# A change to a kernel

A Trainium2 kernel in raw Bass. Each change is traced through the code before it is run; then its result is given, and at the end why.

## The inputs

From the reference program:

~~~python
kernel_name = 'mk_decoder_preln_d1_seqx_r4_3a53ca'
~~~

The reference program's inputs, by name, type and shape:

~~~text
x: float32 [2, 1024, 256]
ctx_1024: float32 [2, 154, 256]
mask_BxS2_ik1: int32 [2, 154]
mask_1xSxS2_ik1: int32 [1, 1024, 154]
L0_attn_ln1_w: float32 [256]
L0_attn_ln1_b: float32 [256]
L0_attn_ln2_w: float32 [256]
L0_attn_ln2_b: float32 [256]
L0_attn_in_proj_w: float32 [1160, 256]
L0_attn_conv_w: float32 [640, 4]
L0_attn_conv_b: float32 [640]
L0_attn_dt_bias: float32 [8]
L0_attn_A_log: float32 [8]
L0_attn_D_param: float32 [8]
L0_attn_norm_w: float32 [512]
L0_attn_out_proj_w: float32 [256, 512]
L0_attn_fc_w: float32 [1024, 256]
L0_attn_fc_b: float32 [1024]
L0_attn_proj_w: float32 [256, 1024]
L0_attn_proj_b: float32 [256]
L0_xattn_Wq: float32 [256, 256]
L0_xattn_bq: float32 [256]
L0_xattn_Wk: float32 [256, 256]
L0_xattn_bk: float32 [256]
L0_xattn_Wv: float32 [256, 256]
L0_xattn_bv: float32 [256]
L0_xattn_Wo: float32 [256, 256]
L0_xattn_bo: float32 [256]
L0_ffn_Wg: float32 [256, 12]
L0_ffn_Wup: float32 [12, 256, 1024]
L0_ffn_bup: float32 [12, 1024]
L0_ffn_Wdown: float32 [12, 1024, 256]
L0_ffn_bdown: float32 [12, 256]
~~~

## The kernel

This version passes the check below. Parts that the changes do not touch are left out, as marked.

~~~python
TW = 128
def build(nc, t):
    import concourse.bass as bass
    from concourse import mybir
    from concourse.alu_op_type import AluOpType as ALU
    from contextlib import ExitStack, contextmanager
    F32, U32, I32 = mybir.dt.float32, mybir.dt.uint32, mybir.dt.int32
    ACT = mybir.ActivationFunctionType
    AX = mybir.AxisListType.X
    ds = bass.ds
    P = 128
    B, L, D = t["x"].shape
    NT = B * L // P
    TG = 4
    NG = NT // TG
    GPB = NG // B
    GW = TG * P
    KB = D // P
    DI = t["out_proj"].shape[0]
    IB = DI // P
    NH = 8
    HD = DI // NH
    NS = 64
    TAPS = 4
    XB = IB + 2
    F = t["fc"].shape[1]
    FB = F // P
    AH, DK = 16, 16
    S2 = t["ctxT"].shape[2]
    KT = S2 // 2
    E, _, H = t["Wup"].shape
    HB = H // P
    NTOK = B * L
    SUB = TW // P
    ROWS = NTOK + TW
    MT = 80
    RW = D + 1 + E
    EPS = 1e-5
    NEG = -3.4028234663852886e38
    with ExitStack() as ctx:
        def sb(name, shape, dt=F32):
            return ctx.enter_context(nc.sbuf_tensor(name, shape, dt))
        def sem(name):
            return ctx.enter_context(nc.semaphore(name))
        ps = ctx.enter_context(nc.psum_tensor("ps", [P, 8, 512], F32))
        X = sb("X", [P, NT, D])
        HR = sb("HR", [P, NT, D])
        consts = sb("consts", [P, 4, P])
        ident, upto, after, ones = (consts[:, i, :] for i in range(4))
# ... lines 50 to 53 left out
        rowv = sb("rowv", [P, t["rows"].shape[0]])
        r1 = sb("r1", [P, 4096])
        r2 = sb("r2", [P, 4096])
        EP = t["in_proj"].shape[1]
# ... lines 58 to 64 left out
        wq, wk, wv, wo = (sb(n, [P, KB, D]) for n in ("wq", "wk", "wv", "wo"))
        ctxT = sb("ctxT", [P, KB, B * S2])
        kbd = sb("kbd", [P, KB, B, 8 * S2])
        vone = sb("vone", [P, 2, B, AH, DK + 1])
        qmask_i = sb("qmask_i", [P, L // P, S2], I32)
        qmask = qmask_i[:, :, :].bitcast(F32)
        kmask_i = sb("kmask_i", [P, B, S2], I32)
        kmask = kmask_i[:, :, :].bitcast(F32)
        wg = sb("wg", [P, KB, E])
        bdn = sb("bdn", [E, D])
        CO = {"ln1w": 0, "ln1b": 2, "ln2w": 4, "ln2b": 6, "fcb": 8, "bq": 16, "bk": 18, "normw": 20,
              "convw": 24, "convb": 24 + XB * TAPS}
        RO = {"dtb": 0, "alog": 8, "dpar": 16, "projb": 16 + DI, "bo": 16 + DI + D, "bv": 16 + DI + 2 * D, "tri": 16 + DI + 3 * D,
              "tstart": 16 + DI + 3 * D + E * E}
        slots = nc.dram_tensor("slots", [E * ROWS, RW], F32, kind="Internal").ap()
        def col(name, i):
            return colv[:, CO[name] + i:CO[name] + i + 1]
        st = sb("st", [P, NT, 6])
        mean = sb("mean", [P, NT])
        var = sb("var", [P, NT])
        std = sb("std", [P, NT])
        rstd = sb("rstd", [P, NT])
# ... lines 87 to 89 left out
        nrm = sb("nrm", [P, TG, D])
        nT = sb("nT", [P, KB, GW])
# ... lines 92 to 98 left out
        SCR = 11136
        scr = sb("scr", [P, SCR])
        at = [0]
        def cut(n):
            at[0] += n
            assert at[0] <= SCR, at
            return scr[:, at[0] - n:at[0]]
# ... lines 106 to 118 left out
        qT = cut(KB * GW).rearrange("p (k n) -> p k n", k=KB)
        sc = [cut(4 * S2).rearrange("p (h n) -> p h n", h=4) for _ in range(2)]
        pr = [cut(4 * S2).rearrange("p (h n) -> p h n", h=4) for _ in range(2)]
        pT = [cut(8 * P).rearrange("p (h n) -> p h n", h=8) for _ in range(2)]
        cx = cut(D)
        cxT = cut(KB * P).rearrange("p (k n) -> p k n", k=KB)
        yT = sb("yT", [P, IB, P])
        sq = sb("sq", [P, DI])
        mk = [sb(f"mk{i}", [P, S2]) for i in range(2)]
        kTs = sb("kTs", [P, B * S2])
        small = {n: sb("s_" + n, [P, TG, NH]) for n in
                 ("raw", "abs", "e", "w", "lw", "wm", "eq", "den", "q", "dt", "a")}
# ... lines 131 to 136 left out
        smx = [sb(f"smx{i}", [P, 4]) for i in range(2)]
        rsum = sb("rsum", [P, AH])
# ... lines 139 to 177 left out
        dve_pad, pool_pad, act_pad, pe_pad, sp_pad = (sem(n) for n in ("dve_pad", "pool_pad", "act_pad", "pe_pad", "sp_pad"))
        dve_names = ("ln_var n_ready nT_ready dt_abs dt_w a_ready conv_done xdt_ready gm_ready w_ready y1_ready "
                     "state_ready yg_ready rms_var h_done wout_ready "
                     "b_var b_n b_nT b_res "
                     "k_flat kv_ready c_var c_n c_q c_sc pT_hi cx_ready c_out c_max "
                     "d_var d_n d_nT d_lg d_shift sel_ready pos_ready cw_ready cwT_ready d_bias tab_ready xT_ready meta_ready y_ready aneg_in").split()
        pe_names = ("nT_ps dt_ps x_ps z_ps c_ps xT_ps bg_ps seg_ps off_ps st_ps y_ps yT_ps op_ps "
                    "b_nT_ps b_up_ps b_dn_ps k_ps v_ps c_nT_ps q_ps sc_ps pT_ps ctx_ps cxT_ps co_ps "
                    "d_nT_ps lg_ps pos_ps cwT_ps db_ps t_ps u_ps dn_ps").split()
        act_names = ("ln_std dt_e dt_lw x_ev x_act z_act c_exp xs_ready e_ready ss_ready rms_std yT_ready "
                     "b_std b_gel c_std p_ready pT_lo cxT_ready d_std d_exp d_gel aneg_exp").split()
        pool_names = "aU_ready xsD_ready xw_ready sdec_ready y1d_ready b_x c_sub rows_gone y_gone".split()
        S = {n: sem(n) for n in dve_names + pe_names + act_names + pool_names}
        def bank(i, n=512):
            return ps[:, i, 0:n]
        def heads(ap):
            return ap.rearrange("p (h n) -> p h n", h=NH)
        def over(ap, n):
            return ap.unsqueeze(2).to_broadcast([ap.shape[0], ap.shape[1], n])
        @contextmanager
        def batch_groups(eng):
            with eng.Fori(0, B) as b:
                with eng.Fori(0, GPB) as gi:
                    yield b, gi, eng.snap(b * GPB + gi)
        def load_expert(eng, e, s):
            for dst, src in ((wup[s], t["Wup"].rearrange("e (k p) f -> e p k f", p=P)),
                             (wdn[s], t["Wdown"].rearrange("e (k p) d -> e p k d", p=P)),
                             (bup[s][:, :], t["bup"])):
                eng.dma_start(dst, src[ds(e, 1)].squeeze(0)).then_inc(exp_in[s], 16)
        block = ctx.enter_context(nc.Block())
        @block.sync
        def _(sp):
# ... lines 210 to 229 left out
            assert len(att) == 9
            sp.wait_ge(S["h_done"], NT + 1)
            sp.wait_ge(S["b_dn_ps"], NT + 1)
            load_expert(sp, 0, 0)
            acc = t["out"].rearrange("(t p) d -> p t d", p=P)
# ... lines 235 to 245 left out
            def read_tile(k):
                at_row = sp.value_load(tiletab[0:1, ds(k, 1)], min_val=0, max_val=E * ROWS - TW)
                sp.wait_ge(S["t_ps"], k + 1)
                sp.wait_ge(S["meta_ready"], k + 1)
                sp.sem_inc(sp_pad, 1)
                sp.dma_start(xt, slots[ds(at_row, TW), :].rearrange("(r p) n -> p r n", p=P)).then_inc(xt_in, 16)
            def feed(e, s, another):
                first = sp.value_load(tab[0:1, ds(E + e, 1)], min_val=0, max_val=60)
                tiles = sp.value_load(tab[0:1, ds(e, 1)], min_val=1, max_val=NTOK // TW)
                read_tile(first + 1)
                if another:
                    sp.wait_ge(S["dn_ps"], first * SUB + 1)
                    sp.sem_inc(sp_pad, 1)
                    load_expert(sp, e + 1, 1 - s)
                with sp.Fori(1, tiles) as j:
                    read_tile(sp.snap(first + j) + 1)
# ... lines 262 to 268 left out
        def _(dve):
            n = [0]
            def c(ins):
                n[0] += 1
                ins.then_inc(dve_step, 1)
            def f():
                dve.wait_ge(dve_step, n[0])
            def restart():
                if n[0]:
                    f()
                dve.sem_clear(dve_step)
                n[0] = 0
            TT, TS, STT = dve.tensor_tensor, dve.tensor_scalar, dve.scalar_tensor_tensor
            def moments(a, m):
                s = slice(a, a + m)
                c(TT(la[:, s], st[:, s, 1], st[:, s, 4], ALU.add))
                c(TT(lb[:, s], st[:, s, 1], st[:, s, 4], ALU.subtract))
                c(TT(lc[:, s], st[:, s, 2], st[:, s, 5], ALU.add))
                f()
                c(TS(mean[:, s], la[:, s], 0.5, None, ALU.mult))
                c(STT(var[:, s], lb[:, s], 0.25, lb[:, s], ALU.mult, ALU.mult))
                c(TS(lc[:, s], lc[:, s], 1.0 / D, EPS, ALU.mult, ALU.add))
                f()
                return TT(var[:, s], lc[:, s], var[:, s], ALU.add)
# ... lines 293 to 385 left out
                    def before(j):
                        s = j % 2
                        i = TG * g + j
                        dve.wait_ge(S["xs_ready"], i + 1 + 1)
                        TT(heads(xdt[s]), heads(xs[s]), over(small["dt"][:, j, :], HD), ALU.mult).then_inc(S["xdt_ready"], 1)
                        dve.wait_ge(S["bg_ps"], i + 1 + 1)
                        c(dve.tensor_copy(bst[s], ps[:, 5, 0:NS]))
                        TT(gm[s], ps[:, 5, P:2 * P], upto, ALU.mult).then_inc(S["gm_ready"], 1)
# ... lines 394 to 429 left out
            with dve.Fori(0, NG) as g:
# ... lines 431 to 433 left out
                f()
                moments(0, TG).then_inc(S["b_var"], 1)
                dve.wait_ge(S["b_std"], g + 1 + 1)
                c(dve.reciprocal(rstd[:, 0:TG], std[:, 0:TG]))
                f()
                dve.wait_ge(S["b_nT_ps"], KB * g + 1)
                for j in range(TG):
                    i = TG * g + j
                    ins = TS(nrm[:, j, :], HR[:, ds(i, 1), :].squeeze(1), mean[:, j:j + 1], rstd[:, j:j + 1],
                             ALU.subtract, ALU.mult)
                    c(ins) if j < TG - 1 else ins.then_inc(S["b_n"], 1)
                for k in range(KB):
                    dve.wait_ge(S["b_nT_ps"], KB * g + k + 1 + 1)
                    TS(nT[:, k, :], bank(k), col("ln2w", k), col("ln2b", k), ALU.mult, ALU.add).then_inc(S["b_nT"], 1)
                for j in range(TG):
                    i = TG * g + j
                    hr = HR[:, ds(i, 1), :].squeeze(1)
                    dve.wait_ge(S["b_dn_ps"], i + 1 + 1)
                    c(TT(hr, hr, ps[:, 6 + j % 2, 0:D], ALU.add))
                    f()
                    TT(hr, hr, rowv[:, RO["projb"]:RO["projb"] + D], ALU.add).then_inc(S["b_res"], 1)
                restart()
            dve.wait_ge(att_in, 9 * 16)
            for k in range(KB):
                dve.wait_ge(S["k_ps"], k + 1 + 1)
                c(TS(kTs[:, :], ps[:, k, 0:B * S2], col("bk", k), None, ALU.add))
                f()
# ... lines 461 to 466 left out
            for kt in range(2):
                for b in range(B):
                    u = kt * B + b
                    dve.wait_ge(S["v_ps"], u + 1 + 1)
                    c(TT(vone[0:KT, kt, b, :, 0:DK], ps[0:KT, 2 + u, 0:D].rearrange("p (h n) -> p h n", h=AH),
                         rowv[0:KT, RO["bv"]:RO["bv"] + D].rearrange("p (h n) -> p h n", h=AH), ALU.add))
            c(TS(qmask, qmask_i[:, :, :], 1, NEG, ALU.is_equal, ALU.mult))
            TS(kmask, kmask_i[:, :, :], 1, NEG, ALU.is_equal, ALU.mult).then_inc(S["kv_ready"], 1)
            restart()
            dve.wait_ge(S["b_x"], NT + 1)
            with batch_groups(dve) as (b, gi, g):
                for j in range(TG):
                    i = TG * g + j
                    c(dve.bn_stats(st[:, j, :], X[:, ds(i, 1), :].squeeze(1)))
                f()
                moments(0, TG).then_inc(S["c_var"], 1)
                dve.wait_ge(S["c_std"], g + 1 + 1)
                c(dve.reciprocal(rstd[:, 0:TG], std[:, 0:TG]))
                f()
                dve.wait_ge(S["c_nT_ps"], KB * g + 1)
                for j in range(TG):
                    i = TG * g + j
                    ins = TS(nrm[:, j, :], X[:, ds(i, 1), :].squeeze(1), mean[:, j:j + 1], rstd[:, j:j + 1],
                             ALU.subtract, ALU.mult)
                    c(ins) if j < TG - 1 else ins.then_inc(S["c_n"], 1)
                for k in range(KB):
                    dve.wait_ge(S["c_nT_ps"], KB * g + k + 1 + 1)
                    ins = dve.tensor_copy(nT[:, k, :], bank(k))
                    ins.then_inc(S["c_q"], 1)
                for k in range(KB):
                    dve.wait_ge(S["q_ps"], KB * g + k + 1 + 1)
                    TS(qT[:, k, :], bank(2 + k), col("bq", k), 1.0 / DK ** 0.5, ALU.add, ALU.mult).then_inc(S["c_q"], 1)
                def scores(u):
                    s = u % 2
                    j = u // 4
                    i = TG * g + j
                    if u % 4 == 0:
                        c(TT(mk[j % 2][:, :], qmask[:, ds(gi * TG + j, 1), :].squeeze(1),
                             kmask[:, ds(b, 1), :].squeeze(1), ALU.min))
                        f()
                    dve.wait_ge(S["sc_ps"], 16 * g + u + 1 + 1)
                    TT(sc[s].rearrange("p (c h) n -> p c h n", c=2),
                       ps[:, 2 + 2 * s:4 + 2 * s, 0:2 * S2].rearrange("p c (h n) -> p c h n", h=2),
                       mk[j % 2][:, :].unsqueeze(1).unsqueeze(1).to_broadcast([P, 2, 2, S2]), ALU.add).then_inc(S["c_sc"], 1)
                    dve.wait_ge(S["c_sc"], 16 * g + u + 1 + 1)
                    dve.tensor_reduce(smx[s][:, :], sc[s], AX, ALU.max).then_inc(S["c_max"], 1)
                def turned(u):
                    s = u % 2
                    dve.wait_ge(S["pT_ps"], 16 * g + u + 1 + 1)
                    dve.tensor_copy(pT[s][0:KT, 4:8, :], ps[0:KT, 7, :].rearrange("p (h n) -> p h n", h=4)).then_inc(S["pT_hi"], 1)
                def normalise(j):
                    i = TG * g + j
                    dve.wait_ge(S["ctx_ps"], i + 1 + 1)
                    acc = ps[:, 1, 0:AH * (DK + 1)].rearrange("p (h n) -> p h n", h=AH)
                    c(dve.reciprocal(rsum[:, :], acc[:, :, DK]))
                    f()
                    TT(cx.rearrange("p (h n) -> p h n", h=AH), acc[:, :, 0:DK], over(rsum[:, :], DK), ALU.mult).then_inc(S["cx_ready"], 1)
                def output(j):
                    i = TG * g + j
                    xr = X[:, ds(i, 1), :].squeeze(1)
                    dve.wait_ge(S["co_ps"], i + 1 + 1)
                    c(TT(xr, xr, ps[:, 0, D:2 * D], ALU.add))
                    f()
                    TT(xr, xr, rowv[:, RO["bo"]:RO["bo"] + D], ALU.add).then_inc(S["c_out"], 1)
                scores(0)
                for u in range(16):
                    if u + 1 < 16:
                        scores(u + 1)
                    turned(u)
                    if u % 4 == 3:
                        normalise(u // 4)
                        output(u // 4)
                dve.wait_ge(S["c_out"], TG * g + TG + 1)
                dve.sem_inc(dve_pad, 1)
                restart()
            c(dve.memset(padrow, 0.0))
            f()
            c(dve.tensor_copy(padrow[:, D:D + 1], tokid[:, NT:NT + 1]))
            c(dve.tensor_copy(run, rowv[:, RO["tstart"]:RO["tstart"] + E]))
            restart()
            with dve.Fori(0, NG) as g:
# ... lines 548 to 550 left out
                f()
                moments(0, TG).then_inc(S["d_var"], 1)
                dve.wait_ge(S["d_std"], g + 1 + 1)
                c(dve.reciprocal(rstd[:, 0:TG], std[:, 0:TG]))
                f()
# ... lines 556 to 558 left out
                for j in range(TG):
                    i = TG * g + j
                    ins = TS(rowx[:, j, 0:D], X[:, ds(i, 1), :].squeeze(1), mean[:, j:j + 1], rstd[:, j:j + 1],
                             ALU.subtract, ALU.mult)
                    c(ins) if j < TG - 1 else ins.then_inc(S["d_n"], 1)
                for k in range(KB):
                    dve.wait_ge(S["d_nT_ps"], KB * g + k + 1 + 1)
                    dve.tensor_copy(nT[:, k, :], bank(k)).then_inc(S["d_nT"], 1)
                dve.wait_ge(S["lg_ps"], g + 1 + 1)
                dve.tensor_copy(lg, ps[:, 2, 0:TG * E].rearrange("p (j e) -> p j e", j=TG)).then_inc(S["d_lg"], 1)
# ... lines 569 to 573 left out
                for j in range(TG):
                    c(dve.max_index(tix[:, j, :], top[:, j, :], lg[:, j, :]))
                TT(tsh, top[:, :, 0:3], top[:, :, 0:1].to_broadcast([P, TG, 3]), ALU.subtract).then_inc(S["d_shift"], 1)
                f()
                c(dve.tensor_copy(tixf, tix))
# ... lines 579 to 584 left out
                TT(sel, sel, oh[:, :, 2, :], ALU.add).then_inc(S["sel_ready"], 1)
                dve.wait_ge(S["d_exp"], g + 1 + 1)
                c(dve.tensor_reduce(tsum, tex, AX, ALU.add))
                f()
# ... lines 589 to 619 left out
            NK = NTOK // TW
# ... lines 621 to 655 left out
            def take_rows(k):
                dve.wait_ge(S["t_ps"], k + 1 + 1)
                dve.tensor_copy(xT, ps[:, 0, 0:KB * TW].rearrange("p (k n) -> p k n", k=KB)).then_inc(S["xT_ready"], 1)
            def take_meta(k):
                dve.tensor_copy(meta, xt[:, :, D:RW]).then_inc(S["meta_ready"], 1)
# ... lines 661 to 680 left out
        def _(act):
            A = act.activation
# ... lines 683 to 690 left out
            with act.Fori(0, NG) as g:
# ... lines 692 to 696 left out
                for k in range(XB):
                    pp = P if k < IB else NS
                    act.wait_ge(S["x_ps"], XB * g + k + 1 + 1)
                    A(pre[0:pp, k, TAPS - 1:TAPS - 1 + GW], ps[0:pp, k % 2, :], ACT.Copy).then_inc(S["x_ev"], 1)
                for j in range(TG):
                    act.wait_ge(S["z_ps"], TG * g + j + 1 + 1)
                    A(zs[:, j, :], bank(j % 2), ACT.Silu).then_inc(S["z_act"], 1)
                for k in range(XB):
                    pp = P if k < IB else NS
# ... lines 706 to 708 left out
                act.wait_ge(S["c_ps"], g + 1 + 1)
                A(cexp[:, :, :, :].rearrange("p a j h -> p (a j h)"), bank(7, 3 * TG * NH), ACT.Exp).then_inc(S["c_exp"], 1)
                def before(j):
                    s = j % 2
                    i = TG * g + j
                    act.wait_ge(S["xT_ps"], i + 1 + 1)
                    A(xs[s], bank(4), ACT.Copy).then_inc(S["xs_ready"], 1)
                    act.wait_ge(S["seg_ps"], i + 1 + 1)
                    A(wgt[s].rearrange("p (c h) n -> p c (h n)", c=2), ps[:, 2:4, :], ACT.Exp).then_inc(S["e_ready"], 1)
                def after_(j):
                    i = TG * g + j
                    act.wait_ge(S["yg_ready"], i + 1 + 1)
                    act.wait_ge(S["ss_ready"], i + 1)
                    A(sq[:, :], ygat[:, j, :], ACT.Square, accum_out=ss[:, j:j + 1]).then_inc(S["ss_ready"], 1)
# ... lines 723 to 727 left out
                act.wait_ge(S["rms_var"], g + 1 + 1)
                A(sstd[:, :], sv[:, :], ACT.Sqrt).then_inc(S["rms_std"], 1)
                for j in range(TG):
                    i = TG * g + j
                    act.wait_ge(S["yT_ps"], i + 1 + 1)
                    A(yT[:, :, :].rearrange("p k n -> p (k n)"), bank(1 + 6 * (j % 2)), ACT.Copy).then_inc(S["yT_ready"], 1)
            with act.Fori(0, NG) as g:
                act.wait_ge(S["b_var"], g + 1 + 1)
                A(std[:, 0:TG], var[:, 0:TG], ACT.Sqrt).then_inc(S["b_std"], 1)
                act.wait_ge(S["b_dn_ps"], TG * g + 1)
                for m in range(FB):
                    act.wait_ge(S["b_up_ps"], FB * g + m + 1 + 1)
                    A(gT[:, m, :], bank(2 + m % 4), ACT.Gelu, bias=col("fcb", m)).then_inc(S["b_gel"], 1)
            with act.Fori(0, NG) as g:
                act.wait_ge(S["c_var"], g + 1 + 1)
                A(std[:, 0:TG], var[:, 0:TG], ACT.Sqrt).then_inc(S["c_std"], 1)
                for u in range(16):
                    s = u % 2
                    act.wait_ge(S["c_sub"], 16 * g + u + 1 + 1)
                    A(pr[s], sc[s], ACT.Exp).then_inc(S["p_ready"], 1)
                    act.wait_ge(S["pT_ps"], 16 * g + u + 1 + 1)
                    A(pT[s][0:KT, 0:4, :].rearrange("p h n -> p (h n)"), ps[0:KT, 6, :], ACT.Copy).then_inc(S["pT_lo"], 1)
                    if u % 4 == 3:
                        i = TG * g + u // 4
                        act.wait_ge(S["cxT_ps"], i + 1 + 1)
                        A(cxT.rearrange("p k n -> p (k n)"), ps[:, 0, 0:D], ACT.Copy).then_inc(S["cxT_ready"], 1)
            with act.Fori(0, NG) as g:
                act.wait_ge(S["d_var"], g + 1 + 1)
                A(std[:, 0:TG], var[:, 0:TG], ACT.Sqrt).then_inc(S["d_std"], 1)
                act.wait_ge(S["d_shift"], g + 1 + 1)
                A(tex[:, :, :], tsh[:, :, :], ACT.Exp).then_inc(S["d_exp"], 1)
            act.wait_ge(S["tab_ready"], 1 + 1)
            def hidden(e, s, ep):
                first = act.value_load(tab[0:1, ds(E + e, 1)], min_val=0, max_val=60)
                tiles = act.value_load(tab[0:1, ds(e, 1)], min_val=1, max_val=NTOK // TW)
                act.wait_ge(exp_in[s], 3 * 16 * ep + 3 * 16)
                act.sem_inc(act_pad, 1)
                with act.Fori(0, tiles) as j:
                    k = act.snap(first + j)
                    act.wait_ge(S["dn_ps"], SUB * k + 1)
                    for m in range(HB):
                        act.wait_ge(S["u_ps"], HB * k + m + 1 + 1)
                        A(eT[:, m, :], bank(2 + m % 4, TW), ACT.Gelu, bias=bup[s][:, m:m + 1]).then_inc(S["d_gel"], 1)
            with act.Fori(0, E // 2) as ep:
                for s in range(2):
                    hidden(act.snap(2 * ep + s), s, ep)
        @block.gpsimd
        def _(pool):
            TT = pool.tensor_tensor
            for name in pool_names:
                pool.sem_inc(S[name], 1)
            with batch_groups(pool) as (b, _, g):
                def before(j):
# ... lines 781 to 784 left out
                    pool.wait_ge(S["seg_ps"], i + 1)
                    TT(aU, upto.unsqueeze(1).to_broadcast([P, NH, P]), over(small["a"][:, j, :], P), ALU.mult).then_inc(S["aU_ready"], 1)
                    pool.wait_ge(S["xs_ready"], i + 1 + 1)
                    TT(xsD[s], xs[s], rowv[:, RO["dpar"]:RO["dpar"] + DI], ALU.mult).then_inc(S["xsD_ready"], 1)
                    if j == 0:
                        pool.wait_ge(S["c_exp"], g + 1 + 1)
                    pool.wait_ge(S["xdt_ready"], i + 1 + 1)
                    TT(heads(xw[s]), heads(xdt[s]), over(cexp[:, 1, j, :], HD), ALU.mult).then_inc(S["xw_ready"], 1)
                def main(j):
                    s = j % 2
                    i = TG * g + j
                    pool.wait_ge(S["state_ready"], i + b + 1 + 1)
                    pool.wait_ge(S["off_ps"], i + 1 + 1)
                    TT(heads(sdec[0:NS, :]), heads(state[0:NS, :]), over(cexp[0:NS, 2, j, :], HD), ALU.mult).then_inc(S["sdec_ready"], 1)
                    pool.wait_ge(S["y1_ready"], i + 1 + 1)
                    pool.wait_ge(S["xsD_ready"], i + 1 + 1)
                    TT(y1, y1, xsD[s], ALU.add).then_inc(S["y1d_ready"], 1)
# ... lines 802 to 842 left out
        def _(pe):
# ... lines 844 to 847 left out
            def turn_group(ready, done, g, src=nrm):
                pe.wait_ge(S[ready], g + 1 + 1)
                for k in range(KB):
                    for j in range(TG):
                        ins = pe.transpose(ps[:, k, j * P:(j + 1) * P], src[:, j, k * P:(k + 1) * P], ident)
                    ins.then_inc(S[done], 1)
# ... lines 854 to 937 left out
            pe.wait_ge(mlp_in, 2 * 16)
            pe.wait_ge(S["h_done"], NT + 1)
            with pe.Fori(0, NG) as g:
                turn_group("b_n", "b_nT_ps", g)
                pe.wait_ge(S["b_nT"], KB * g + KB + 1)
                for m in range(FB):
                    pe.wait_ge(S["b_gel"], FB * g + max(m - 3, 0) + 1)
                    for k in range(KB):
                        ins = mm(bank(2 + m % 4), wfc[:, k, m * P:(m + 1) * P], nT[:, k, :], start=(k == 0), stop=(k == KB - 1))
                    ins.then_inc(S["b_up_ps"], 1)
                pe.wait_ge(S["b_gel"], FB * g + FB + 1)
                for j in range(TG):
                    i = TG * g + j
                    pe.wait_ge(S["b_res"], TG * g + max(j - 1, 0) + 1)
                    for m in range(FB):
                        ins = mm(ps[:, 6 + j % 2, 0:D], gT[:, m, j * P:(j + 1) * P], wproj[:, m, :], start=(m == 0), stop=(m == FB - 1))
                    ins.then_inc(S["b_dn_ps"], 1)
            pe.wait_ge(att_in, 9 * 16)
            pe.wait_ge(S["b_nT"], KB * NG + 1)
            for m in range(KB):
                for k in range(KB):
                    ins = mm(ps[:, m, 0:B * S2], wk[:, k, m * P:(m + 1) * P], ctxT[:, k, :], start=(k == 0), stop=(k == KB - 1))
                ins.then_inc(S["k_ps"], 1)
            for kt in range(2):
                for b in range(B):
                    for k in range(KB):
                        c0 = b * S2 + kt * KT
                        ins = mm(ps[0:KT, 2 + kt * B + b, 0:D], ctxT[:, k, c0:c0 + KT], wv[:, k, :], start=(k == 0), stop=(k == KB - 1))
                    ins.then_inc(S["v_ps"], 1)
            pe.wait_ge(S["kv_ready"], 1 + 1)
            with pe.Fori(0, B) as b:
                with pe.Fori(0, GPB) as gi:
                    g = pe.snap(b * GPB + gi)
                    pe.wait_ge(S["c_out"], TG * g + 1)
                    turn_group("c_n", "c_nT_ps", g)
                    for m in range(KB):
                        pe.wait_ge(S["c_q"], 2 * KB * g + KB + 1)
                        for k in range(KB):
                            ins = mm(bank(2 + m), wq[:, k, m * P:(m + 1) * P], nT[:, k, :], start=(k == 0), stop=(k == KB - 1))
                        ins.then_inc(S["q_ps"], 1)
                    pe.wait_ge(S["c_q"], 2 * KB * g + 2 * KB + 1)
                    def scores(u):
                        s, j, k, q = u % 2, u // 4, u % 4 // 2, u % 2
                        pe.wait_ge(S["c_sc"], 16 * g + max(u - 1, 0) + 1)
                        for r in range(2):
                            c0 = (4 * q + 2 * r) * S2
                            ins = mm(ps[:, 2 + 2 * s + r, 0:2 * S2], qT[:, k, j * P:(j + 1) * P],
                                     kbd[:, k, ds(b, 1), c0:c0 + 2 * S2].squeeze(1), start=True, stop=True)
                        ins.then_inc(S["sc_ps"], 1)
                    def values(u):
                        s, j, q = u % 2, u // 4, u % 4
                        pe.wait_ge(S["p_ready"], 16 * g + u + 1 + 1)
                        pe.wait_ge(S["pT_lo"], 16 * g + u + 1)
                        pe.wait_ge(S["pT_hi"], 16 * g + u + 1)
                        for h in range(4):
                            for kt in range(2):
                                w = 2 * h + kt
                                ins = pe.transpose(ps[0:KT, 6 + w // 4, (w % 4) * P:(w % 4 + 1) * P],
                                                   pr[s][:, h, kt * KT:(kt + 1) * KT], ident)
                        ins.then_inc(S["pT_ps"], 1)
                        pe.wait_ge(S["pT_lo"], 16 * g + u + 1 + 1)
                        pe.wait_ge(S["pT_hi"], 16 * g + u + 1 + 1)
                        if q == 0:
                            pe.wait_ge(S["cx_ready"], TG * g + j + 1)
                        for h in range(4):
                            hh = 4 * q + h
                            for kt in range(2):
                                ins = mm(ps[:, 1, hh * (DK + 1):(hh + 1) * (DK + 1)], pT[s][0:KT, 2 * h + kt, :],
                                         vone[0:KT, kt, ds(b, 1), hh, :].squeeze(1), start=(kt == 0), stop=(kt == 1))
                        if q == 3:
                            ins.then_inc(S["ctx_ps"], 1)
                    def output(j):
                        i = TG * g + j
                        pe.wait_ge(S["cx_ready"], i + 1 + 1)
                        pe.wait_ge(S["c_out"], i + 1)
                        for k in range(KB):
                            ins = pe.transpose(ps[:, 0, k * P:(k + 1) * P], cx[:, k * P:(k + 1) * P], ident)
                        ins.then_inc(S["cxT_ps"], 1)
                        pe.wait_ge(S["cxT_ready"], i + 1 + 1)
                        for k in range(KB):
                            ins = mm(ps[:, 0, D:2 * D], cxT[:, k, :], wo[:, k, :], start=(k == 0), stop=(k == KB - 1))
                        ins.then_inc(S["co_ps"], 1)
                    scores(0)
                    for u in range(16):
                        if u + 1 < 16:
                            scores(u + 1)
                        values(u)
                        if u % 4 == 3:
                            output(u // 4)
            pe.wait_ge(S["c_out"], NT + 1)
            with pe.Fori(0, NG) as g:
                turn_group("d_n", "d_nT_ps", g, rowx)
# ... lines 1030 to 1045 left out
                for j in range(TG):
                    pe.wait_ge(S["d_bias"], TG * g + max(j - 1, 0) + 1)
                    mm(ps[:, 5 + j % 2, 0:D], cwT[:, j, :], bdn[:, :], start=True, stop=True).then_inc(S["db_ps"], 1)
            def turn_tile(k):
                pe.wait_ge(xt_in, 16 * (k + 1))
                pe.wait_ge(S["xT_ready"], k + 1)
                for m in range(KB):
                    for r in range(SUB):
                        ins = pe.transpose(ps[:, 0, m * TW + r * P:m * TW + (r + 1) * P], xt[:, r, m * P:(m + 1) * P], ident)
                ins.then_inc(S["t_ps"], 1)
            pe.wait_ge(S["d_bias"], NT + 1)
            pe.wait_ge(S["tab_ready"], 1 + 1)
            turn_tile(0)
# ... lines 1059 to 1082 left out
def kernel(**inputs):
# ... lines 1084 to 1091 left out
    P = 128
    idx = np.arange(P)
    def cols(v):
        return v.reshape(-1, P).T
    def halves(v):
        out = np.zeros((P, v.shape[1]), v.dtype)
        out[:v.shape[0]] = v
        return out
# ... lines 1100 to 1128 left out
    t = {k: nc.dram_tensor("in_" + k, v.shape, mybir.dt.from_np(v.dtype), kind="ExternalInput").ap()
         for k, v in arrays.items()}
    t["out"] = nc.dram_tensor("out_x", (2048 + P, 256), mybir.dt.float32, kind="ExternalOutput").ap()
# ... lines 1132 to 1135 left out
~~~

## The check

Each version is built for the chip and then run in the instruction-level simulator with its race detector on. The run must end, and the outputs must be finite and agree with the reference within bounds. A version can fail by a data race, a semaphore race, a deadlock, NaN or inf, wrong values, a read of memory that it has not written, or a refusal by the build. The simulator fills memory that was never written with NaN and refuses most reads of bytes that still belong to an earlier tile.

## Change 1, to the kernel above

~~~diff
--- before.py
+++ after.py
@@ -124,7 +124,7 @@
         cxT = cut(KB * P).rearrange("p (k n) -> p k n", k=KB)
         yT = sb("yT", [P, IB, P])
         sq = sb("sq", [P, DI])
-        mk = [sb(f"mk{i}", [P, S2]) for i in range(2)]
+        mk = sb("mk", [P, S2])
         kTs = sb("kTs", [P, B * S2])
         small = {n: sb("s_" + n, [P, TG, NH]) for n in
                  ("raw", "abs", "e", "w", "lw", "wm", "eq", "den", "q", "dt", "a")}
@@ -179,13 +179,13 @@
         dve_names = ("ln_var n_ready nT_ready dt_abs dt_w a_ready conv_done xdt_ready gm_ready w_ready y1_ready "
                      "state_ready yg_ready rms_var h_done wout_ready "
                      "b_var b_n b_nT b_res "
-                     "k_flat kv_ready c_var c_n c_q c_sc pT_hi cx_ready c_out c_max "
+                     "kv_ready c_var c_n c_nT c_q c_sc cx_ready c_out c_max "
                      "d_var d_n d_nT d_lg d_shift sel_ready pos_ready cw_ready cwT_ready d_bias tab_ready xT_ready meta_ready y_ready aneg_in").split()
         pe_names = ("nT_ps dt_ps x_ps z_ps c_ps xT_ps bg_ps seg_ps off_ps st_ps y_ps yT_ps op_ps "
-                    "b_nT_ps b_up_ps b_dn_ps k_ps v_ps c_nT_ps q_ps sc_ps pT_ps ctx_ps cxT_ps co_ps "
+                    "b_nT_ps b_up_ps b_dn_ps k_ps v_ps c_nT_ps q_ps sc_ps pT_ps val_ps ctx_ps cxT_ps co_ps "
                     "d_nT_ps lg_ps pos_ps cwT_ps db_ps t_ps u_ps dn_ps").split()
         act_names = ("ln_std dt_e dt_lw x_ev x_act z_act c_exp xs_ready e_ready ss_ready rms_std yT_ready "
-                     "b_std b_gel c_std p_ready pT_lo cxT_ready d_std d_exp d_gel aneg_exp").split()
+                     "b_std b_gel c_std p_ready pT_ready cxT_ready d_std d_exp d_gel aneg_exp").split()
         pool_names = "aU_ready xsD_ready xw_ready sdec_ready y1d_ready b_x c_sub rows_gone y_gone".split()
         S = {n: sem(n) for n in dve_names + pe_names + act_names + pool_names}
         def bank(i, n=512):
@@ -473,72 +473,98 @@
             c(TS(qmask, qmask_i[:, :, :], 1, NEG, ALU.is_equal, ALU.mult))
             TS(kmask, kmask_i[:, :, :], 1, NEG, ALU.is_equal, ALU.mult).then_inc(S["kv_ready"], 1)
             restart()
-            dve.wait_ge(S["b_x"], NT + 1)
-            with batch_groups(dve) as (b, gi, g):
-                for j in range(TG):
-                    i = TG * g + j
-                    c(dve.bn_stats(st[:, j, :], X[:, ds(i, 1), :].squeeze(1)))
-                f()
-                moments(0, TG).then_inc(S["c_var"], 1)
-                dve.wait_ge(S["c_std"], g + 1 + 1)
-                c(dve.reciprocal(rstd[:, 0:TG], std[:, 0:TG]))
-                f()
+            with dve.Fori(0, NG) as g:
+                dve.wait_ge(S["b_x"], TG * g + TG + 1)
+                dve.sem_inc(dve_pad, 1)
+                for j in range(TG):
+                    c(dve.bn_stats(st[:, ds(TG * g + j, 1), :].squeeze(1), X[:, ds(TG * g + j, 1), :].squeeze(1)))
+                restart()
+            moments(0, NT).then_inc(S["c_var"], 1)
+            dve.wait_ge(S["c_std"], 1 + 1)
+            c(dve.reciprocal(rstd[:, :], std[:, :]))
+            f()
+            def att_norm(g, j):
+                i = TG * g + j
                 dve.wait_ge(S["c_nT_ps"], KB * g + 1)
-                for j in range(TG):
-                    i = TG * g + j
-                    ins = TS(nrm[:, j, :], X[:, ds(i, 1), :].squeeze(1), mean[:, j:j + 1], rstd[:, j:j + 1],
-                             ALU.subtract, ALU.mult)
-                    c(ins) if j < TG - 1 else ins.then_inc(S["c_n"], 1)
-                for k in range(KB):
-                    dve.wait_ge(S["c_nT_ps"], KB * g + k + 1 + 1)
-                    ins = dve.tensor_copy(nT[:, k, :], bank(k))
-                    ins.then_inc(S["c_q"], 1)
+                ins = TS(nrm[:, j, :], X[:, ds(i, 1), :].squeeze(1), mean[:, ds(i, 1)], rstd[:, ds(i, 1)],
+                         ALU.subtract, ALU.mult)
+                c(ins) if j < TG - 1 else ins.then_inc(S["c_n"], 1)
+            def att_turned(g, k):
+                dve.wait_ge(S["c_nT_ps"], KB * g + k + 1 + 1)
+                dve.tensor_copy(nT[:, k, :], bank(0)).then_inc(S["c_nT"], 1)
+            def att_query(g):
                 for k in range(KB):
                     dve.wait_ge(S["q_ps"], KB * g + k + 1 + 1)
                     TS(qT[:, k, :], bank(2 + k), col("bq", k), 1.0 / DK ** 0.5, ALU.add, ALU.mult).then_inc(S["c_q"], 1)
-                def scores(u):
-                    s = u % 2
-                    j = u // 4
-                    i = TG * g + j
-                    if u % 4 == 0:
-                        c(TT(mk[j % 2][:, :], qmask[:, ds(gi * TG + j, 1), :].squeeze(1),
-                             kmask[:, ds(b, 1), :].squeeze(1), ALU.min))
-                        f()
-                    dve.wait_ge(S["sc_ps"], 16 * g + u + 1 + 1)
-                    TT(sc[s].rearrange("p (c h) n -> p c h n", c=2),
-                       ps[:, 2 + 2 * s:4 + 2 * s, 0:2 * S2].rearrange("p c (h n) -> p c h n", h=2),
-                       mk[j % 2][:, :].unsqueeze(1).unsqueeze(1).to_broadcast([P, 2, 2, S2]), ALU.add).then_inc(S["c_sc"], 1)
-                    dve.wait_ge(S["c_sc"], 16 * g + u + 1 + 1)
-                    dve.tensor_reduce(smx[s][:, :], sc[s], AX, ALU.max).then_inc(S["c_max"], 1)
-                def turned(u):
-                    s = u % 2
-                    dve.wait_ge(S["pT_ps"], 16 * g + u + 1 + 1)
-                    dve.tensor_copy(pT[s][0:KT, 4:8, :], ps[0:KT, 7, :].rearrange("p (h n) -> p h n", h=4)).then_inc(S["pT_hi"], 1)
-                def normalise(j):
-                    i = TG * g + j
-                    dve.wait_ge(S["ctx_ps"], i + 1 + 1)
-                    acc = ps[:, 1, 0:AH * (DK + 1)].rearrange("p (h n) -> p h n", h=AH)
-                    c(dve.reciprocal(rsum[:, :], acc[:, :, DK]))
-                    f()
-                    TT(cx.rearrange("p (h n) -> p h n", h=AH), acc[:, :, 0:DK], over(rsum[:, :], DK), ALU.mult).then_inc(S["cx_ready"], 1)
-                def output(j):
-                    i = TG * g + j
-                    xr = X[:, ds(i, 1), :].squeeze(1)
-                    dve.wait_ge(S["co_ps"], i + 1 + 1)
-                    c(TT(xr, xr, ps[:, 0, D:2 * D], ALU.add))
-                    f()
-                    TT(xr, xr, rowv[:, RO["bo"]:RO["bo"] + D], ALU.add).then_inc(S["c_out"], 1)
-                scores(0)
+            def att_scores(g, u):
+                s = u % 2
+                if u % 4 == 0:
+                    c(TT(mk[:, :], qmask[:, ds((g % GPB) * TG + u // 4, 1), :].squeeze(1),
+                         kmask[:, ds(g // GPB, 1), :].squeeze(1), ALU.min))
+                    f()
+                dve.wait_ge(S["sc_ps"], 16 * g + u + 1 + 1)
+                if not (first_group(g) and u < 2):
+                    dve.wait_ge(S["p_ready"], 16 * g + u - 1 + 1)
+                TT(sc[s].rearrange("p (c h) n -> p c h n", c=2),
+                   ps[:, 2 + 2 * s:4 + 2 * s, 0:2 * S2].rearrange("p c (h n) -> p c h n", h=2),
+                   mk[:, :].unsqueeze(1).unsqueeze(1).to_broadcast([P, 2, 2, S2]), ALU.add).then_inc(S["c_sc"], 1)
+                dve.wait_ge(S["c_sc"], 16 * g + u + 1 + 1)
+                dve.sem_inc(dve_pad, 1)
+                dve.tensor_reduce(smx[s][:, :], sc[s], AX, ALU.max).then_inc(S["c_max"], 1)
+            def first_group(g):
+                return isinstance(g, int) and g == 0
+            def att_normalise(g, j):
+                dve.wait_ge(S["ctx_ps"], TG * g + j + 1 + 1)
+                dve.sem_inc(dve_pad, 1)
+                acc = ps[:, 1, 0:AH * (DK + 1)].rearrange("p (h n) -> p h n", h=AH)
+                c(dve.reciprocal(rsum[:, :], acc[:, :, DK]))
+                f()
+                TT(cx.rearrange("p (h n) -> p h n", h=AH), acc[:, :, 0:DK], over(rsum[:, :], DK), ALU.mult).then_inc(S["cx_ready"], 1)
+            def att_output(g, j):
+                i = TG * g + j
+                xr = X[:, ds(i, 1), :].squeeze(1)
+                dve.wait_ge(S["co_ps"], i + 1 + 1)
+                c(TT(xr, xr, ps[:, 0, D:2 * D], ALU.add))
+                f()
+                TT(xr, xr, rowv[:, RO["bo"]:RO["bo"] + D], ALU.add).then_inc(S["c_out"], 1)
+            def att_group(g, following):
                 for u in range(16):
-                    if u + 1 < 16:
-                        scores(u + 1)
-                    turned(u)
-                    if u % 4 == 3:
-                        normalise(u // 4)
-                        output(u // 4)
+                    if u % 4 == 1 and u > 4:
+                        att_normalise(g, u // 4 - 1)
+                    if following is not None:
+                        if u < 2:
+                            att_norm(following, 2 * u)
+                            att_norm(following, 2 * u + 1)
+                        if u == 4:
+                            att_turned(following, 0)
+                        if u == 9:
+                            att_turned(following, 1)
+                        if u == 14:
+                            att_query(following)
+                    if u % 4 == 3 and u > 4:
+                        att_output(g, u // 4 - 1)
+                    if u < 14:
+                        att_scores(g, u + 2)
+                if following is not None:
+                    att_scores(following, 0)
+                att_normalise(g, TG - 1)
+                if following is not None:
+                    att_scores(following, 1)
+                att_output(g, TG - 1)
                 dve.wait_ge(S["c_out"], TG * g + TG + 1)
                 dve.sem_inc(dve_pad, 1)
                 restart()
+            for j in range(TG):
+                att_norm(0, j)
+            for k in range(KB):
+                att_turned(0, k)
+            att_query(0)
+            for u in range(2):
+                att_scores(0, u)
+            restart()
+            with dve.Fori(0, NG - 1) as g:
+                att_group(g, dve.snap(g + 1))
+            att_group(NG - 1, None)
             c(dve.memset(padrow, 0.0))
             f()
             c(dve.tensor_copy(padrow[:, D:D + 1], tokid[:, NT:NT + 1]))
@@ -738,19 +764,33 @@
                 for m in range(FB):
                     act.wait_ge(S["b_up_ps"], FB * g + m + 1 + 1)
                     A(gT[:, m, :], bank(2 + m % 4), ACT.Gelu, bias=col("fcb", m)).then_inc(S["b_gel"], 1)
-            with act.Fori(0, NG) as g:
-                act.wait_ge(S["c_var"], g + 1 + 1)
-                A(std[:, 0:TG], var[:, 0:TG], ACT.Sqrt).then_inc(S["c_std"], 1)
+            act.wait_ge(S["c_var"], 1 + 1)
+            A(std[:, :], var[:, :], ACT.Sqrt).then_inc(S["c_std"], 1)
+            def att_exp(g, u):
+                s = u % 2
+                act.wait_ge(S["c_sub"], 16 * g + u + 1 + 1)
+                act.sem_inc(act_pad, 1)
+                A(pr[s], sc[s], ACT.Exp).then_inc(S["p_ready"], 1)
+            def att_group(g, following):
                 for u in range(16):
-                    s = u % 2
-                    act.wait_ge(S["c_sub"], 16 * g + u + 1 + 1)
-                    A(pr[s], sc[s], ACT.Exp).then_inc(S["p_ready"], 1)
                     act.wait_ge(S["pT_ps"], 16 * g + u + 1 + 1)
-                    A(pT[s][0:KT, 0:4, :].rearrange("p h n -> p (h n)"), ps[0:KT, 6, :], ACT.Copy).then_inc(S["pT_lo"], 1)
-                    if u % 4 == 3:
-                        i = TG * g + u // 4
-                        act.wait_ge(S["cxT_ps"], i + 1 + 1)
-                        A(cxT.rearrange("p k n -> p (k n)"), ps[:, 0, 0:D], ACT.Copy).then_inc(S["cxT_ready"], 1)
+                    A(pT[u % 2][0:KT, :, :].rearrange("p (c h) n -> p c (h n)", c=2), ps[0:KT, 6:8, :], ACT.Copy).then_inc(S["pT_ready"], 1)
+                    if u % 4 == 1 and u > 4:
+                        att_turn(g, u // 4 - 1)
+                    if u < 14:
+                        att_exp(g, u + 2)
+                att_turn(g, TG - 1)
+                if following is not None:
+                    for u in range(2):
+                        att_exp(following, u)
+            def att_turn(g, j):
+                act.wait_ge(S["cxT_ps"], TG * g + j + 1 + 1)
+                A(cxT.rearrange("p k n -> p (k n)"), ps[:, 0, 0:D], ACT.Copy).then_inc(S["cxT_ready"], 1)
+            for u in range(2):
+                att_exp(0, u)
+            with act.Fori(0, NG - 1) as g:
+                att_group(g, act.snap(g + 1))
+            att_group(NG - 1, None)
             with act.Fori(0, NG) as g:
                 act.wait_ge(S["d_var"], g + 1 + 1)
                 A(std[:, 0:TG], var[:, 0:TG], ACT.Sqrt).then_inc(S["d_std"], 1)
@@ -964,66 +1004,98 @@
                         c0 = b * S2 + kt * KT
                         ins = mm(ps[0:KT, 2 + kt * B + b, 0:D], ctxT[:, k, c0:c0 + KT], wv[:, k, :], start=(k == 0), stop=(k == KB - 1))
                     ins.then_inc(S["v_ps"], 1)
+            def att_turn(g, k):
+                pe.wait_ge(S["c_n"], g + 1 + 1)
+                if not (isinstance(g, int) and k == 0):
+                    pe.wait_ge(S["c_nT"], KB * g + k + 1) if isinstance(g, int) else pe.wait_ge(S["c_out"], TG * g - TG * (1 - k) - k * (TG - 1) + 1)
+                for j in range(TG):
+                    ins = pe.transpose(ps[:, 0, j * P:(j + 1) * P], nrm[:, j, k * P:(k + 1) * P], ident)
+                ins.then_inc(S["c_nT_ps"], 1)
+            def att_query(g):
+                pe.wait_ge(S["c_nT"], KB * g + KB + 1)
+                for m in range(KB):
+                    for k in range(KB):
+                        ins = mm(bank(2 + m), wq[:, k, m * P:(m + 1) * P], nT[:, k, :], start=(k == 0), stop=(k == KB - 1))
+                    ins.then_inc(S["q_ps"], 1)
+            def att_scores(g, u):
+                s, j, k, q = u % 2, u // 4, u % 4 // 2, u % 2
+                if u < 2:
+                    pe.wait_ge(S["c_q"], KB * g + KB + 1)
+                if not (isinstance(g, int) and u < 2):
+                    pe.wait_ge(S["c_sc"], 16 * g + u - 1 + 1)
+                for r in range(2):
+                    c0 = (4 * q + 2 * r) * S2
+                    ins = mm(ps[:, 2 + 2 * s + r, 0:2 * S2], qT[:, k, j * P:(j + 1) * P],
+                             kbd[:, k, ds(g // GPB, 1), c0:c0 + 2 * S2].squeeze(1), start=True, stop=True)
+                ins.then_inc(S["sc_ps"], 1)
+            def att_weights(g, u):
+                s = u % 2
+                pe.wait_ge(S["p_ready"], 16 * g + u + 1 + 1)
+                pe.wait_ge(S["pT_ready"], 16 * g + u + 1)
+                for h in range(4):
+                    for kt in range(2):
+                        w = 2 * h + kt
+                        ins = pe.transpose(ps[0:KT, 6 + w // 4, (w % 4) * P:(w % 4 + 1) * P],
+                                           pr[s][:, h, kt * KT:(kt + 1) * KT], ident)
+                ins.then_inc(S["pT_ps"], 1)
+            def att_values(g, u):
+                s, j, q = u % 2, u // 4, u % 4
+                pe.wait_ge(S["pT_ready"], 16 * g + u + 1 + 1)
+                if q == 0:
+                    pe.wait_ge(S["cx_ready"], TG * g + j + 1)
+                for h in range(4):
+                    hh = 4 * q + h
+                    for kt in range(2):
+                        ins = mm(ps[:, 1, hh * (DK + 1):(hh + 1) * (DK + 1)], pT[s][0:KT, 2 * h + kt, :],
+                                 vone[0:KT, kt, ds(g // GPB, 1), hh, :].squeeze(1), start=(kt == 0), stop=(kt == 1))
+                ins.then_inc(S["val_ps"], 1) if q < 3 else ins.then_inc(S["ctx_ps"], 1)
+            def att_context(g, j):
+                i = TG * g + j
+                pe.wait_ge(S["cx_ready"], i + 1 + 1)
+                pe.wait_ge(S["c_out"], i + 1)
+                for k in range(KB):
+                    ins = pe.transpose(ps[:, 0, k * P:(k + 1) * P], cx[:, k * P:(k + 1) * P], ident)
+                ins.then_inc(S["cxT_ps"], 1)
+            def att_output(g, j):
+                i = TG * g + j
+                pe.wait_ge(S["cxT_ready"], i + 1 + 1)
+                for k in range(KB):
+                    ins = mm(ps[:, 0, D:2 * D], cxT[:, k, :], wo[:, k, :], start=(k == 0), stop=(k == KB - 1))
+                ins.then_inc(S["co_ps"], 1)
+            def att_group(g, following):
+                for u in range(16):
+                    if u < 14:
+                        att_scores(g, u + 2)
+                    elif u == 14 and following is not None:
+                        pe.wait_ge(S["c_sc"], 16 * g + 14 + 1 + 1)
+                        att_query(following)
+                    att_weights(g, u)
+                    if u > 0:
+                        att_values(g, u - 1)
+                    if following is not None and u == 3:
+                        att_turn(following, 0)
+                    if following is not None and u == 8:
+                        att_turn(following, 1)
+                    if u % 4 == 1 and u > 4:
+                        att_context(g, u // 4 - 1)
+                    if u % 4 == 2 and u > 4:
+                        att_output(g, u // 4 - 1)
+                if following is not None:
+                    att_scores(following, 0)
+                att_values(g, 15)
+                if following is not None:
+                    att_scores(following, 1)
+                att_context(g, TG - 1)
+                att_output(g, TG - 1)
+            for k in range(KB):
+                att_turn(0, k)
+            att_query(0)
             pe.wait_ge(S["kv_ready"], 1 + 1)
-            with pe.Fori(0, B) as b:
-                with pe.Fori(0, GPB) as gi:
-                    g = pe.snap(b * GPB + gi)
-                    pe.wait_ge(S["c_out"], TG * g + 1)
-                    turn_group("c_n", "c_nT_ps", g)
-                    for m in range(KB):
-                        pe.wait_ge(S["c_q"], 2 * KB * g + KB + 1)
-                        for k in range(KB):
-                            ins = mm(bank(2 + m), wq[:, k, m * P:(m + 1) * P], nT[:, k, :], start=(k == 0), stop=(k == KB - 1))
-                        ins.then_inc(S["q_ps"], 1)
-                    pe.wait_ge(S["c_q"], 2 * KB * g + 2 * KB + 1)
-                    def scores(u):
-                        s, j, k, q = u % 2, u // 4, u % 4 // 2, u % 2
-                        pe.wait_ge(S["c_sc"], 16 * g + max(u - 1, 0) + 1)
-                        for r in range(2):
-                            c0 = (4 * q + 2 * r) * S2
-                            ins = mm(ps[:, 2 + 2 * s + r, 0:2 * S2], qT[:, k, j * P:(j + 1) * P],
-                                     kbd[:, k, ds(b, 1), c0:c0 + 2 * S2].squeeze(1), start=True, stop=True)
-                        ins.then_inc(S["sc_ps"], 1)
-                    def values(u):
-                        s, j, q = u % 2, u // 4, u % 4
-                        pe.wait_ge(S["p_ready"], 16 * g + u + 1 + 1)
-                        pe.wait_ge(S["pT_lo"], 16 * g + u + 1)
-                        pe.wait_ge(S["pT_hi"], 16 * g + u + 1)
-                        for h in range(4):
-                            for kt in range(2):
-                                w = 2 * h + kt
-                                ins = pe.transpose(ps[0:KT, 6 + w // 4, (w % 4) * P:(w % 4 + 1) * P],
-                                                   pr[s][:, h, kt * KT:(kt + 1) * KT], ident)
-                        ins.then_inc(S["pT_ps"], 1)
-                        pe.wait_ge(S["pT_lo"], 16 * g + u + 1 + 1)
-                        pe.wait_ge(S["pT_hi"], 16 * g + u + 1 + 1)
-                        if q == 0:
-                            pe.wait_ge(S["cx_ready"], TG * g + j + 1)
-                        for h in range(4):
-                            hh = 4 * q + h
-                            for kt in range(2):
-                                ins = mm(ps[:, 1, hh * (DK + 1):(hh + 1) * (DK + 1)], pT[s][0:KT, 2 * h + kt, :],
-                                         vone[0:KT, kt, ds(b, 1), hh, :].squeeze(1), start=(kt == 0), stop=(kt == 1))
-                        if q == 3:
-                            ins.then_inc(S["ctx_ps"], 1)
-                    def output(j):
-                        i = TG * g + j
-                        pe.wait_ge(S["cx_ready"], i + 1 + 1)
-                        pe.wait_ge(S["c_out"], i + 1)
-                        for k in range(KB):
-                            ins = pe.transpose(ps[:, 0, k * P:(k + 1) * P], cx[:, k * P:(k + 1) * P], ident)
-                        ins.then_inc(S["cxT_ps"], 1)
-                        pe.wait_ge(S["cxT_ready"], i + 1 + 1)
-                        for k in range(KB):
-                            ins = mm(ps[:, 0, D:2 * D], cxT[:, k, :], wo[:, k, :], start=(k == 0), stop=(k == KB - 1))
-                        ins.then_inc(S["co_ps"], 1)
-                    scores(0)
-                    for u in range(16):
-                        if u + 1 < 16:
-                            scores(u + 1)
-                        values(u)
-                        if u % 4 == 3:
-                            output(u // 4)
+            for u in range(2):
+                att_scores(0, u)
+            with pe.Fori(0, NG - 1) as g:
+                att_group(g, pe.snap(g + 1))
+            att_group(NG - 1, None)
             pe.wait_ge(S["c_out"], NT + 1)
             with pe.Fori(0, NG) as g:
                 turn_group("d_n", "d_nT_ps", g, rowx)
~~~

### Trace

1. The hunks in order.
- `mk` becomes one SBUF tensor instead of two.
- Names: `k_flat`, `pT_hi` and `pT_lo` go; `c_nT`, `val_ps` and `pT_ready` come.
- DVE: LayerNorm moments for all NT tiles at once (`st`, `mean`, `var`, `std`, `rstd`, `c_var`, `c_std`). The group body is pipelined: `att_norm`/`att_turned`/`att_query` of the following group sit inside group g. Both transposes are read from bank 0.
- ACT: one Sqrt; one copy of banks 6 and 7 into `pT`; exps run two steps ahead; `cxT` is delayed.
- PE: `turn_group` into banks 0 and 1 becomes `att_turn` into bank 0. Scores run two ahead, values one behind, context and output are delayed and share bank 0.

2. Who raises the new names? Each semaphore in `S` starts at 1, hence the "+ 1" in every wait on one of them. The printed Pool loop does this over `pool_names`; the matching DVE, PE and ACT lines are left out. `c_nT` is raised by `att_turned`, `pT_ready` by the ACT copy, and `val_ps` has no waiter. Whether an omitted line (461 to 466) used `k_flat` is not shown, so nothing rests on it.

3. Moments. `bn_stats` runs per tile after `b_x >= TG*g+TG+1`, and `restart()` drains each trip. `moments(0, NT)` fits `st`, `mean` and `var`, all NT wide. ACT fills all of `std` before `c_std` reaches 2, and `rstd` is followed by `f()`. `nrm` for the following group is rewritten only after `c_nT_ps >= KB*g'+1`, which means group g's transposes have read it. This closes.

4. Scores, banks 2 to 5. PE score u waits for `c_sc` 16g+u, which is u-1 increments in the group, so u-2 has been read from the same bank pair. The query matmuls write banks 2 and 3 after `c_sc >= 16g+14+2`, so score 14 has been evacuated; score 15 uses banks 4 and 5. DVE rewrites `qT` after `q_ps`. That follows PE score 15 (issued at u=13), and the Trainium skill's page on TensorE states that matmuls complete in program order. For g'=1, u=0, PE waits for `c_sc` 16, hence 15 increments, and bank 2 is free once `c_q` shows that `qT` is complete. This closes.

5. `sc`, `pr`, `pT`. DVE's write of `sc[s]` for u waits for `p_ready` 16g+u, so exp u-2 is done. At u=0 of g'=1 that is 15 exps, so exp 14 of group 0. Exp u+2 into `pr[s]` follows ACT's own wait for `pT_ps` of u. ACT's copy into `pT[s]` for u waits for `pT_ps` of u, which PE issues after values u-2. This closes. The single `mk` is rewritten at u=4 after DVE has waited for `c_sc` of u=3, so its reader is finished.

6. Can the pipeline deadlock? PE at u=8 waits for `c_out` of tile 0. DVE gives it at u=7 from `co_ps`, PE gives that at u=6 from `cxT_ready`, and ACT gives that at u=5 from PE's context at u=5. That context needs `cx_ready`, which DVE raises at u=5 from `ctx_ps` (values 3, PE u=4). At the tail, PE issues scores(f,0), values 15, scores(f,1), context 3, while DVE takes scores(f,0), normalise 3, scores(f,1), output 3. Each item is produced before it is needed, so no cycle appears.

7. Bank 0, following chunk 0. PE at u=3 waits for `c_out >= 4g+1`, so every tile of earlier groups has been read. It writes columns 0 to 511. DVE copies them at u=4 in `att_turned(following, 0)`. PE next writes bank 0 in `att_context(g, 0)` at u=5, behind `cx_ready >= 4g+2`. DVE raises that in `att_normalise(g, 0)` at u=5, after the copy in the strict FIFO queue and behind `ctx_ps` and `f()`. Is queue order alone enough for the copy's read? The skill describes the Vector engine as starting the next operation only after the pipe empties, unless that operation is not held, with warnings about visibility that concern read-after-write. The copy's reads precede the `cx_ready` instruction by the reciprocal and its wait. This place closes.

8. Bank 0, following chunk 1. PE at u=8 runs `att_turn(following, 1)`. With g'=g+1 the wait is `c_out >= 4g+4-3+1 = 4g+2`, so tile 0's output is done, which DVE reached at u=7 after chunk 0's copy. The four transposes fill bank 0, columns 0 to 511. Which comes first on DVE at u=9? The loop body begins with
`if u % 4 == 1 and u > 4: att_normalise(g, u // 4 - 1)`, so tile 1 is normalised and `cx_ready` reaches 4g+3. Only then does `if u == 9: att_turned(following, 1)` issue `tensor_copy(nT[:, k, :], bank(0))`. This is the opposite order to u=4 and u=5.

9. Does PE wait for that copy before bank 0 is written again? At u=9 PE runs:
- `att_scores(g, 11)`, waiting for `c_sc` 16g+11, which is score 9, issued on DVE at u=7.
- `att_weights(g, 9)`, waiting for `p_ready` of 9 and `pT_ready` of 8. Exp 9 comes from the same earlier score.
- `att_values(g, 8)`, waiting for `pT_ready` of 8 and `cx_ready` 4g+3, which is the normalise before the copy.
- `att_context(g, 1)`, waiting for `cx_ready` 4g+3 and `c_out` 4g+2. Neither comes after the copy.

The context then transposes into `ps[:, 0, 0:256]`, half of what the DVE copy reads. `c_nT`, the copy's own semaphore, is awaited in the loop only by `att_query(following)` at u=14. For g=0 the numbers are `cx_ready` 3 and `c_out` 2 against a needed `c_nT` of 5 (1 + 2 for group 0 + 2 for group 1). So a PE write and a DVE read of the same bytes in one bank have no order between them. It recurs in every trip of `Fori(0, NG - 1)`.

10. Could the timing hide it? `att_values(g, 8)` may sit between `cx_ready` and the transposes, so the copy may start first, but it is a 512-column PSUM read and no wait bounds it. The skill's PSUM page says two engines in one bank and quadrant at once raise a collision. Values may come out right on some schedule; the order is absent on all of them.

11. Two further bank 0 uses: context 2 at u=13 waits for `c_out` of tile 1 (DVE u=11, after the copy at u=9), and tile 3 waits likewise. The last group has no following group. Bank 1 is guarded by `cx_ready` at q=0, and banks 6 and 7 by `pT_ready`. These close.

12. Weighing: no deadlock, refusal or unwritten read follows from the printed lines. The fault found is bank 0 at u=9 of the first loop trip: `att_context(g, 1)` on PE against `att_turned(following, 1)` on DVE. The race detector is expected to report it before any comparison of values.

Verdict before the run: it fails with a data race (chance of passing: 5 in 100).

### Result

The version failed with a data race.

~~~text
PsumBankConflict: PSUM bank conflict (core 0): PE WRITE(ps) and the earlier DVE READ(ps) both use PSUM bank 0, partitions 0-31, and nothing orders them: the earlier instruction is DVE instruction #596 and engine PE is only synchronized with DVE instructions through #595.
Prior Instruction I-1415 : DVE TensorCopy wait:S[c_nT_ps]>=R[DVE_tmp_1412] out=[dt.float32@nT_set+512:[[1024, 128], [1, 512]]] in=[dt.float32@ps_set:[[4096, 128], [1, 512]]]  update:S[c_nT]++1
Current Instruction I-3872 :  PE Matmult wait:S[c_out]>=R[PE_tmp_3745] out=[dt.float32@ps_set:[[4096, 128], [1, 128]]] in=[dt.float32@consts_set:[[512, 128], [1, 128]], dt.float32@scr_set+5536:[[11136, 128], [1, 128]]] start_tensor_calc=True stop_tensor_calc=True is_transpose=True tile_size=(128, 128) tile_position=(0, 0) 
~~~

## Trying a fix

Step 9 found this fault: DVE #596, I-1415, is the copy that raises `c_nT`. PE Matmult I-3872 writes bank 0 knowing DVE only through #595, the `cx_ready` instruction of `att_normalise(g, 1)`. The copy must precede that increment.

~~~diff
--- before.py
+++ after.py
@@ -538,5 +538,5 @@
                         if u == 4:
                             att_turned(following, 0)
-                        if u == 9:
+                        if u == 8:
                             att_turned(following, 1)
                         if u == 14:
~~~

At u=8 the copy precedes tile 1's normalise, so `cx_ready` at 4g+3 covers its read before `att_context(g, 1)`. The risk is a deadlock, since DVE now waits before score 10. PE's turn at u=8 needs only score 8, exp 8, the `pT` copy of 7 and tile 0's `c_out`, all issued by u=7. A fault in unprinted Pool lines, or a later one hidden so far, remains possible. Chance of passing: 88 in 100.

The patched version passed the check.

The patched version passed, which confirms the new order and no deadlock in the simulator; it was not run on a chip. It cures the fault by moving one copy. It gives up some slack: DVE waits for PE's chunk 1 transposes before normalising tile 1 and taking score 10. "The copy must precede" is too strong, since a PE wait on `c_nT` could also supply the order. "Needs only" omits `c_n`, raised at u=1. The printed code shows no other place to mend.

## Why change 1 failed

The deciding rule, from the message, is that a PE write and a DVE read of one bank need an order.

Before the change, the group's query matmuls waited for both copies through `c_q` before any context transpose used bank 0.

A chip could be harmed (not run). The Trainium skill's page on PSUM says overlapping accesses to one bank and quadrant raise an error and can return wrong data, and the transposes also overwrite columns 0 to 255 that the copy must read. Timing might hide it on some runs.

The trace in hindsight. The forecast was right. Steps 8 and 9 decided it and hold: the normalise precedes the copy on DVE, and `cx_ready` 3 and `c_out` 2 at g=0 leave `c_nT` short of a guaranteed 5.

Step 2 rested partly on left-out lines, since the starting increments of the DVE, PE and ACT semaphores are not printed. Step 3 did not cover the widths of `la`, `lb` and `lc`, also left out. The patched version, which keeps both pieces of code, settles these for the simulator. It also bears out the absence of a deadlock in step 6, with the copy now one step earlier. Step 7's pair at u=4 and u=5 is ordered through the later `cx_ready`; the patched version gives chunk 1 the same order.

To carry over. When software pipelining lets two uses share a PSUM bank, check for each new write that some wait needs, directly or through the waits of other engines, an increment carried by the previous reader or by a later compute instruction or drain on that reader's queue, or one made behind a wait that covers the reader; an increment issued just before that reader, such as `cx_ready` here, does not cover it.
